# Transformer layers with self-attention, cross-attention and top-two expert routing

A Trainium2 kernel in raw Bass, and a series of changes to it. Each change is traced through the code, then its result is given.

The kernel runs phases of `Fori` trips, and `Loop` keeps one instruction list per engine. `do` and `dma` return tokens that count increments of a line's semaphore (1 for compute, 16 for a DMA), and `wait` turns tokens into semaphore waits; a `Buffer` holds the tokens of its writers in `ready` and those that allow reuse in `free`. For attention, `project_parts` splits a projection into three parts on scalar and vector, `send_parts` stores them to a DRAM scratch from sync, and `stack_parts` loads them back as 96 stacked rows. `attend` takes row maxima from those rows, `shift_rows` puts the negated maxima into three further rows of `qs`, and `key_major` then forms shifted scores on tensor and their exponentials on scalar. Two lanes of sequences are interleaved in the lists, each with its own `Work`.

## The inputs

The reference program's inputs, by name, type and shape:

~~~text
x: float32 [16, 256, 256]
ctx_1024: float32 [16, 77, 256]
mask_1x1xSxS_ik0: int32 [1, 1, 256, 256]
L0_xattn_mq_w: float32 [16, 256, 16]
L0_xattn_mq_b: float32 [16, 16]
L0_xattn_mk_w: float32 [16, 256, 16]
L0_xattn_mk_b: float32 [16, 16]
L0_xattn_mv_w: float32 [16, 256, 16]
L0_xattn_mv_b: float32 [16, 16]
L0_xattn_m_proj_w: float32 [256, 256]
L0_xattn_m_proj_b: float32 [256]
L0_xattn_cq_w: float32 [16, 256, 16]
L0_xattn_cq_b: float32 [16, 16]
L0_xattn_ck_w: float32 [16, 256, 16]
L0_xattn_ck_b: float32 [16, 16]
L0_xattn_cv_w: float32 [16, 256, 16]
L0_xattn_cv_b: float32 [16, 16]
L0_xattn_c_proj_w: float32 [256, 256]
L0_xattn_c_proj_b: float32 [256]
L0_xattn_f_w1: float32 [256, 1024]
L0_xattn_f_b1: float32 [1024]
L0_xattn_f_w2: float32 [1024, 256]
L0_xattn_f_b2: float32 [256]
L0_xattn_ln1_g: float32 [256]
L0_xattn_ln1_b: float32 [256]
L0_xattn_ln2_g: float32 [256]
L0_xattn_ln2_b: float32 [256]
L0_xattn_ln3_g: float32 [256]
L0_xattn_ln3_b: float32 [256]
L1_xattn_sa_wq: float32 [256, 256]
L1_xattn_sa_bq: float32 [256]
L1_xattn_sa_wk: float32 [256, 256]
L1_xattn_sa_bk: float32 [256]
L1_xattn_sa_wv: float32 [256, 256]
L1_xattn_sa_bv: float32 [256]
L1_xattn_sa_wo: float32 [256, 256]
L1_xattn_sa_bo: float32 [256]
L1_xattn_ca_wq: float32 [256, 256]
L1_xattn_ca_bq: float32 [256]
L1_xattn_ca_wk: float32 [256, 256]
L1_xattn_ca_bk: float32 [256]
L1_xattn_ca_wv: float32 [256, 256]
L1_xattn_ca_bv: float32 [256]
L1_xattn_ca_wo: float32 [256, 256]
L1_xattn_ca_bo: float32 [256]
L1_xattn_ln1_g: float32 [256]
L1_xattn_ln1_b: float32 [256]
L1_xattn_ln2_g: float32 [256]
L1_xattn_ln2_b: float32 [256]
L1_xattn_ln3_g: float32 [256]
L1_xattn_ln3_b: float32 [256]
L1_xattn_router_w: float32 [256, 8]
L1_xattn_router_b: float32 [8]
L1_xattn_e_w1: float32 [8, 256, 1024]
L1_xattn_e_b1: float32 [8, 1024]
L1_xattn_e_w2: float32 [8, 1024, 256]
L1_xattn_e_b2: float32 [8, 256]
L2_xattn_sa_wq: float32 [256, 256]
L2_xattn_sa_bq: float32 [256]
L2_xattn_sa_wk: float32 [256, 256]
L2_xattn_sa_bk: float32 [256]
L2_xattn_sa_wv: float32 [256, 256]
L2_xattn_sa_bv: float32 [256]
L2_xattn_sa_wo: float32 [256, 256]
L2_xattn_sa_bo: float32 [256]
L2_xattn_ca_wq: float32 [256, 256]
L2_xattn_ca_bq: float32 [256]
L2_xattn_ca_wk: float32 [256, 256]
L2_xattn_ca_bk: float32 [256]
L2_xattn_ca_wv: float32 [256, 256]
L2_xattn_ca_bv: float32 [256]
L2_xattn_ca_wo: float32 [256, 256]
L2_xattn_ca_bo: float32 [256]
L2_xattn_ff_w1: float32 [1024, 256]
L2_xattn_ff_b1: float32 [1024]
L2_xattn_ff_w2: float32 [256, 1024]
L2_xattn_ff_b2: float32 [256]
L2_xattn_ln1_g: float32 [256]
L2_xattn_ln1_b: float32 [256]
L2_xattn_ln2_g: float32 [256]
L2_xattn_ln2_b: float32 [256]
L2_xattn_ln3_g: float32 [256]
L2_xattn_ln3_b: float32 [256]
L3_xattn_Wq: float32 [256, 256]
L3_xattn_bq: float32 [256]
L3_xattn_Wk: float32 [256, 256]
L3_xattn_bk: float32 [256]
L3_xattn_Wv: float32 [256, 256]
L3_xattn_bv: float32 [256]
L3_xattn_Wo: float32 [256, 256]
L3_xattn_ln_gamma: float32 [256]
L3_xattn_ln_beta: float32 [256]
~~~

## The kernel

This version passes the check below. Parts that the changes do not touch are left out, as marked.

~~~python
from contextlib import ExitStack
import numpy as np
import concourse.bass as bass
import concourse.mybir as mybir
F32, BF16 = mybir.dt.float32, mybir.dt.bfloat16
I32, U32 = mybir.dt.int32, mybir.dt.uint32
ALU = mybir.AluOpType
ACT = mybir.ActivationFunctionType
AX = mybir.AxisListType
P = 128
B, S, D = 16, 256, 256
H, HD = 16, 16
C = 77
FF, E = 1024, 8
LANES = 2
NB = 2 * LANES
TRIPS = B // NB
KT = D // P
FT = FF // P
QT = S // P
NPART = 3
STACK = 6 * HD
EPS = 1e-5
GROUP = S
UNROLL = 2
GROUPS = -(-(2 * B * S // GROUP + E) // UNROLL) * UNROLL
SW = 10.5
LEAD = 12.0
NEG = -float(2 ** 100)
SCALE = HD ** -0.5
class Token:
    def __init__(self, line, k, back=0):
        self.line, self.k, self.back = line, k, back
    @property
    def prev(self):
        return Token(self.line, self.k, 1)
class Late:
    def __init__(self):
        self.tokens = ()
class Line:
    def __init__(self, sem, step, ahead):
        self.sem, self.step, self.ahead, self.n = sem, step, ahead, 0
    def count(self):
        self.n += 1
        return Token(self, self.n)
class Loop:
    ENGINES = ("sync", "tensor", "scalar", "vector", "gpsimd")
    def __init__(self, nc, ctx, name, trips):
        self.nc, self.ctx, self.name, self.trips = nc, ctx, name, trips
        self.queue = {e: [] for e in self.ENGINES}
        self.before = []
        self.lines = {}
        self.owner = {}
        self.carrier = {e: ctx.enter_context(nc.semaphore(f"{name}_{e}_waits")) for e in self.ENGINES}
    def line(self, name, owner, step):
        if name not in self.lines:
            sem = self.ctx.enter_context(self.nc.semaphore(f"{self.name}_{name}"))
            self.lines[name] = Line(sem, step, not (owner == "gpsimd" and step == 16))
            self.owner[name] = owner
        return self.lines[name]
    def do(self, engine, emit):
        line = self.line(f"{engine}_done", engine, 1)
        self.queue[engine].append(("do", emit, line))
        return line.count()
    def quiet(self, engine, emit):
        self.queue[engine].append(("do", emit, None))
    def dma(self, engine, stream, emit):
        line = self.line(f"dma_{stream}", engine, 16)
        self.queue[engine].append(("do", emit, line))
        return line.count()
    def dma_ahead(self, stream, emit):
        name = f"dma_{stream}"
        if name not in self.lines:
            self.line(name, "gpsimd", 16).ahead = True
        line = self.lines[name]
        self.queue["gpsimd"].append(("next", emit, line))
        self.before.append(("next", emit, line))
        return line.count()
    def wait_ahead(self, token):
        self.queue["gpsimd"].append(("wait", (token,), True))
        self.before.append(("wait", token, None))
    def wait(self, engine, *tokens, alone=None):
        self.queue[engine].append(("wait", tokens, engine in ("sync", "gpsimd") if alone is None else alone))
    def emit(self, block):
        for engine in self.ENGINES:
            getter = {"sync": block.sync, "tensor": block.tensor, "scalar": block.scalar,
                      "vector": block.vector, "gpsimd": block.gpsimd}[engine]
            getter(lambda eng, engine=engine: self.run(engine, eng))
    def run(self, engine, eng):
# ... lines 90 to 99 left out
        with eng.Fori(0, self.trips) as i:
# ... lines 101 to 103 left out
            for kind, what, line in self.queue[engine]:
                if kind != "wait":
                    ins = what(following if kind == "next" else i)
                    if line is not None:
                        ins.then_inc(line.sem, line.step)
                    continue
                for t in flat(what):
                    assert t.line.ahead or not t.back
                    level = t.k + (t.line.n if t.line.ahead and not t.back else 0)
                    if seen.get(id(t.line), -1) >= level:
                        continue
# ... lines 115 to 121 left out
def flat(tokens):
    for t in tokens:
        if isinstance(t, Token):
            yield t
        elif isinstance(t, Late):
            yield from (x.prev for x in flat(t.tokens))
        else:
            yield from flat(t)
class Buffer:
    def __init__(self, ap):
        self.ap, self.ready, self.carried = ap, (), Late()
        self.free = (self.carried,)
    def written(self, *tokens):
        self.ready, self.free = tokens, ()
    def read(self, *tokens):
        self.free += tokens
    def close(self):
        self.carried.tokens = () if self.free == (self.carried,) else self.free
class View:
    def __init__(self, base, ap):
        self.base, self.ap = base, ap
    @property
    def free(self):
        return self.base.free
    @property
    def ready(self):
        return self.base.ready
    def written(self, *tokens):
        self.base.written(*tokens)
    def read(self, *tokens):
        self.base.read(*tokens)
class Ring:
    def __init__(self, aps):
        self.buffers, self.at = [Buffer(ap) for ap in aps], 0
    def next(self):
        self.at += 1
        return self.buffers[(self.at - 1) % len(self.buffers)]
def whole(handle):
    return handle[tuple(slice(None) for _ in handle.shape)]
class Work:
    def __init__(self, nc, ctx, name, loop, tiles, psum_of=None):
        self.nc, self.ctx, self.name, self.loop = nc, ctx, name, loop
        self.nt, self.t = tiles, tiles * P
        self.all = []
        if psum_of is not None:
            self.sc, self.pj = psum_of.sc, psum_of.pj
            self.pv = self.psum("pv", [1])
    def sb(self, name, shape, dt=F32):
        return whole(self.ctx.enter_context(self.nc.sbuf_tensor(f"{self.name}_{name}", shape, dt)))
    def buffer(self, name, shape, dt=F32):
        b = Buffer(self.sb(name, shape, dt))
        self.all.append(b)
        return b
    def ring(self, name, n, shape, dt=F32):
        r = Ring([self.sb(f"{name}{k}", shape, dt) for k in range(n)])
        self.all += r.buffers
        return r
    def psum(self, name, banks, width=512):
        r = Ring([whole(self.ctx.enter_context(self.nc.psum_tensor(f"{self.name}_{name}{k}", [P, b, width], F32)))
                  for k, b in enumerate(banks)])
        self.all += r.buffers
        return r
    def close(self):
        for b in self.all:
            b.close()
def take_turns(first, second, lead):
    ready = [[0.0, 0, first], [lead, 1, second]]
    tensor_free = 0.0
    while ready:
        ready.sort(key=lambda c: c[:2])
        try:
            held, latency = next(ready[0][2])
        except StopIteration:
            ready.pop(0)
            continue
        tensor_free = max(tensor_free, ready[0][0]) + held
        ready[0][0] = tensor_free + latency
def lane(steps, w, first):
    for b in range(first, NB, LANES):
        yield from steps(w, b)
def to_features(w, x, scale=None, bias=None):
    nc, loop = w.nc, w.loop
    dst = w.xt.next()
    loop.wait("scalar", dst.free)
    puts = []
    for b in range(w.nt // QT):
        bank = w.pj.next()
        loop.wait("tensor", bank.free, x.ready)
        for k in range(KT):
            for q in range(QT):
                turned = loop.do("tensor", lambda i, b=b, k=k, q=q, bank=bank: nc.tensor.transpose(
                    bank.ap[:, 0, k * S + q * P:k * S + (q + 1) * P], x.ap[:, QT * b + q, k * P:(k + 1) * P], w.identf))
        x.read(turned)
        loop.wait("scalar", turned)
        if scale is None:
            put = loop.do("scalar", lambda i, b=b, bank=bank: nc.scalar.activation(
                dst.ap[:, :, b * S:(b + 1) * S], bank.ap[:, 0, :].rearrange("p (k t) -> p k t", k=KT), ACT.Copy))
        else:
            for k in range(KT):
                put = loop.do("scalar", lambda i, b=b, k=k, bank=bank: nc.scalar.activation(
                    dst.ap[:, k, b * S:(b + 1) * S], bank.ap[:, 0, k * S:(k + 1) * S], ACT.Identity,
                    bias=bias[:, k:k + 1], scale=scale[:, k:k + 1]))
        bank.free = (put,)
        puts.append(put)
    dst.written(*puts)
    return dst
def normalise(w, x, out):
# ... lines 229 to 237 left out
    loop.wait("gpsimd", got, rs.free)
    e = loop.do("gpsimd", lambda i: nc.gpsimd.tensor_scalar(rs.ap[:, 0, :], mv.ap[:, :, 1], EPS, None, ALU.add))
    loop.wait("gpsimd", e)
    r = loop.do("gpsimd", lambda i: nc.gpsimd.tensor_tensor(rs.ap[:, 1, :], rs.ap[:, 0, :], w.minus_half, ALU.pow))
    yield 0, 5.5
    loop.wait("vector", r, out.free)
    for t in range(w.nt):
        put = loop.do("vector", lambda i, t=t: nc.vector.tensor_scalar(
            out.ap[:, t, :], x.ap[:, t, :], mv.ap[:, t, 0:1], rs.ap[:, 1, t:t + 1], ALU.subtract, ALU.mult))
    x.read(put)
    mv.free = rs.free = (put,)
    out.written(put)
    yield 0, 1.5
def gain_and_shift(w, x, g, b):
    nc, loop = w.nc, w.loop
    over = lambda row: row.unsqueeze(1).broadcast_to([P, w.nt, D])
    loop.wait("gpsimd", x.ready, x.free)
    m = loop.do("gpsimd", lambda i: nc.gpsimd.tensor_tensor(x.ap, x.ap, over(g), ALU.mult))
    loop.wait("gpsimd", m)
    a = loop.do("gpsimd", lambda i: nc.gpsimd.tensor_tensor(x.ap, x.ap, over(b), ALU.add))
    x.written(a)
def project_parts(w, weight, bias, x, n, parts):
    nc, loop = w.nc, w.loop
    rest = w.rest
    loop.wait("scalar", parts.free)
    loop.wait("vector", rest.free)
    bank = w.pj.next()
    loop.wait("tensor", bank.free, x.ready)
    for m in range(KT):
        for k in range(KT):
            mm = loop.do("tensor", lambda i, k=k, m=m: nc.tensor.matmul(
                bank.ap[:, 0, m * n:(m + 1) * n], weight[:, k, m * P:(m + 1) * P], x.ap[:, k, 0:n],
                start=(k == 0), stop=(k == KT - 1)))
    x.read(mm)
    loop.wait("scalar", mm)
    for m in range(KT):
        p1 = loop.do("scalar", lambda i, m=m: nc.scalar.activation(
            parts.ap[:, 0, m, 0:n], bank.ap[:, 0, m * n:(m + 1) * n], ACT.Identity, bias=bias[:, m:m + 1]))
    loop.wait("vector", p1)
    for m in range(KT):
        r1 = loop.do("vector", lambda i, m=m: nc.vector.scalar_tensor_tensor(
            rest.ap[:, m, 0:n], bank.ap[:, 0, m * n:(m + 1) * n], bias[:, m:m + 1], parts.ap[:, 0, m, 0:n],
            ALU.add, ALU.subtract))
    bank.free = (r1,)
    loop.wait("scalar", r1)
    p2 = loop.do("scalar", lambda i: nc.scalar.activation(parts.ap[:, 1, :, 0:n], rest.ap[:, :, 0:n], ACT.Copy))
    loop.wait("vector", p2)
    p3 = loop.do("vector", lambda i: nc.vector.tensor_tensor(
        parts.ap[:, 2, :, 0:n], rest.ap[:, :, 0:n], parts.ap[:, 1, :, 0:n], ALU.subtract))
    rest.free = (p3,)
    parts.each = (p1, p2, p3)
    parts.written(p3)
def send_parts(w, parts, scratch, n, name):
    nc, loop = w.nc, w.loop
    put_v = scratch.ap[:, 0:D * n].rearrange("s (m p t) -> s p m t", m=KT, p=P)
    loop.wait("sync", scratch.free)
    sent = []
    for s in range(NPART):
        loop.wait("sync", parts.each[s])
        sent.append(loop.dma("sync", f"{w.name}_{name}_out{s}", lambda i, s=s: nc.sync.dma_start(
            put_v[s], parts.ap[:, s, :, 0:n])))
    parts.read(*sent)
    scratch.each = sent
    scratch.written(*sent)
def stack_parts(w, scratch, stacked, n, runs, name):
    nc, loop = w.nc, w.loop
    get_v = scratch.ap[:, 0:D * n].rearrange("s (d x) -> s d x", d=HD)
    loop.wait("sync", stacked.free)
    for first, count, same in runs:
        rows = slice(first * HD, (first + count) * HD)
        if same is None:
            src, last = get_v[0:count], count - 1
        else:
            src, last = get_v[same:same + 1].broadcast_to([count, HD, H * n]), same
        loop.wait("sync", scratch.each[last])
        back = loop.dma("sync", f"{w.name}_{name}_in", lambda i, rows=rows, src=src: nc.sync.dma_start(
            stacked.ap[rows].rearrange("r h t -> r (h t)"), src))
    scratch.free = (back,)
    stacked.written(back)
Q_RUNS = [(0, 3, 0), (3, 2, 1), (5, 1, 2)]
K_RUNS = [(5, 1, None), (3, 2, None), (0, 3, None)]
def project_values(w, weight, x, tiles, values):
    nc, loop = w.nc, w.loop
    bank = w.pj.next()
    loop.wait("tensor", bank.free, x.ready)
    for j, (at, keys) in enumerate(tiles):
        for k in range(KT):
            mm = loop.do("tensor", lambda i, j=j, at=at, keys=keys, k=k: nc.tensor.matmul(
                bank.ap[0:keys, 0, j * D:(j + 1) * D], x.ap[:, k, at:at + keys], weight[:, k, :],
                start=(k == 0), stop=(k == KT - 1)))
    x.read(mm)
    loop.wait("vector", values.free, mm)
    n, keys = len(tiles), tiles[0][1]
    put = loop.do("vector", lambda i: nc.vector.tensor_copy(
        values.ap[0:keys, 0:n, :, 0:HD],
        bank.ap[0:keys, 0, 0:n * D].rearrange("p (t h d) -> p t h d", h=H, d=HD)))
    bank.free = (put,)
    values.written(put)
def attend(w, qs, ks, values, n, causal, mask, heads_t, bv):
    nc, loop = w.nc, w.loop
    G = 2
    key_tiles = -(-n // P)
    maxima = w.maxima
    loop.wait("vector", maxima.free)
    def add_mask(ap, m):
        return loop.do("tensor", lambda i: nc.tensor.matmul(ap, w.identb, m, start=False, stop=True))
    def query_major(hp):
        bank = w.sc.next()
        loop.wait("tensor", bank.free, qs.ready, ks.ready)
        for j in range(G):
            h = G * hp + j
            off = 0
            for q in range(QT):
                m = P * (q + 1) if causal else n
                mm = loop.do("tensor", lambda i, j=j, h=h, q=q, m=m, off=off: nc.tensor.matmul(
                    bank.ap[:, j, off:off + m], qs.ap[0:STACK, h, q * P:(q + 1) * P],
                    ks.ap[0:STACK, h, 0:m], start=True, stop=(mask is None)))
                if mask is not None:
                    mo, mw = (off + q * P, P) if causal else (off, n)
                    mm = add_mask(bank.ap[:, j, mo:mo + mw], mask[0][:, q, :])
                off += m
        loop.wait("vector", mm)
        heads = slice(G * hp, G * (hp + 1))
        if causal:
            off = 0
            for q in range(QT):
                m = P * (q + 1)
                r = loop.do("vector", lambda i, q=q, m=m, off=off: nc.vector.tensor_reduce(
                    maxima.ap[:, q, heads], bank.ap[:, :, off:off + m], AX.X, ALU.max))
                off += m
        else:
            r = loop.do("vector", lambda i: nc.vector.tensor_reduce(
                maxima.ap[:, :, heads].rearrange("p q h -> p h q"),
                bank.ap[:, :, 0:QT * n].rearrange("p j (q n) -> p j q n", q=QT), AX.X, ALU.max))
        bank.free = (r,)
        return r
    def shift_rows(got_max):
        bank = w.pj.next()
        loop.wait("tensor", bank.free, got_max)
        for q in range(QT):
            tr = loop.do("tensor", lambda i, q=q: nc.tensor.transpose(
                bank.ap[0:H, 0, q * P:(q + 1) * P], maxima.ap[:, q, :], w.identf))
        maxima.free = (tr,)
        nm, rest = w.shift, w.rest.ap[0:H, 0, :]
        src = bank.ap[0:H, 0, 0:S]
        loop.wait("scalar", tr, nm.free)
        p1 = loop.do("scalar", lambda i: nc.scalar.mul(nm.ap[:, 0, :], src, -1.0))
        loop.wait("vector", p1, w.rest.free)
        r1 = loop.do("vector", lambda i: nc.vector.scalar_tensor_tensor(
            rest, src, -1.0, nm.ap[:, 0, :], ALU.mult, ALU.subtract))
        bank.free = (r1,)
        loop.wait("vector", r1)
        p2 = loop.do("vector", lambda i: nc.vector.tensor_copy(nm.ap[:, 1, :], rest))
        loop.wait("vector", p2)
        p3 = loop.do("vector", lambda i: nc.vector.tensor_tensor(nm.ap[:, 2, :], rest, nm.ap[:, 1, :], ALU.subtract))
        w.rest.free = (p3,)
        for s in range(NPART):
            loop.wait("sync", (p1, p2, p3)[s])
            back = loop.dma("sync", f"{w.name}_shift_in", lambda i, s=s: nc.sync.dma_start(
                qs.ap[STACK + s:STACK + s + 1, :, :], nm.ap[:, s, :]))
        nm.free = (back,)
        return back
    spans = []
    width = 0
    for kt in range(key_tiles):
        q0 = kt * P if causal else 0
        spans.append((min(P, n - kt * P), q0, S - q0, width))
        width += S - q0
    rows = min(P, n)
    def key_major(g, shifted):
        pr = w.prob.next()
        for hp in range(2):
            bank = w.sc.next()
            loop.wait("tensor", bank.free, shifted)
            for j in range(G):
                h = 4 * g + G * hp + j
                for kt, (kn, q0, qn, at) in enumerate(spans):
                    mm = loop.do("tensor", lambda i, bank=bank, j=j, h=h, kt=kt, kn=kn, q0=q0, qn=qn, at=at: nc.tensor.matmul(
                        bank.ap[0:kn, j, at:at + qn], ks.ap[0:STACK + NPART, h, kt * P:kt * P + kn],
                        qs.ap[0:STACK + NPART, h, q0:q0 + qn], start=True, stop=(mask is None)))
                    if mask is not None:
                        mn = P if causal else qn
                        mm = add_mask(bank.ap[:, j, at:at + mn], mask[1][:, kt, :])
            loop.wait("scalar", mm, pr.free)
            ex = loop.do("scalar", lambda i, hp=hp, bank=bank: nc.scalar.activation(
                pr.ap[0:rows, G * hp:G * (hp + 1), 0:width], bank.ap[0:rows, :, 0:width], ACT.Exp, scale=SCALE))
            bank.free = (ex,)
        pr.written(ex)
        return pr, mm
    def weigh_values(g, pr, o_bank):
        loop.wait("tensor", pr.ready, values.ready, o_bank.free)
        base = (g % 2) * S
        for kt, (kn, q0, qn, at) in enumerate(spans):
            for j in range(4):
                mm = loop.do("tensor", lambda i, j=j, kt=kt, kn=kn, q0=q0, qn=qn, at=at: nc.tensor.matmul(
                    o_bank.ap[32 * j:32 * j + 32, 0, base + q0:base + S],
                    values.ap[0:kn, kt, 4 * g + j, :], pr.ap[0:kn, j, at:at + qn],
                    start=(kt == 0), stop=(kt == key_tiles - 1), tile_position=(0, 32 * j)))
        pr.free = (mm,)
        return mm
    for hp in range(H // G):
        got_max = query_major(hp)
        yield (1.0, 0.3) if n > P else (0.5, 0.4)
    shifted = shift_rows(got_max)
    yield 0.4, 6.5
    pending, raws = None, []
    for g in range(H // 4 + 1):
        if g < H // 4:
            pr, scored = key_major(g, shifted)
            yield (2.0, 0) if n > P else (0.9, 0.7)
        if pending is not None:
            if (g - 1) % 2 == 0:
                o_bank = w.pv.next()
            mm = weigh_values(g - 1, pending, o_bank)
            if (g - 1) % 2 == 1:
                raw = w.raw.next()
                loop.wait("vector", mm, raw.free)
                ev = loop.do("vector", lambda i, raw=raw, o_bank=o_bank: nc.vector.tensor_copy(
                    raw.ap, o_bank.ap[:, 0, :]))
                raw.written(ev)
                o_bank.free = (ev,)
                raws.append(raw)
            yield 0.8, 0
        pending = pr
    qs.free = ks.free = (scored,)
    values.free = (mm,)
    yield 0, 1
    normed = w.normed
    loop.wait("vector", normed.free)
    for q in range(QT):
# ... lines 468 to 476 left out
        rc = loop.do("vector", lambda i, q=q, per_head=per_head: nc.vector.reciprocal(
            w.recip[:, q, :], per_head[:, :, HD]))
        loop.wait("vector", rc)
        mu = loop.do("vector", lambda i, per_head=per_head, q=q: nc.vector.tensor_tensor(
            normed.ap[:, q, :].rearrange("p (h c) -> p h c", c=HD), per_head[:, :, 0:HD],
            w.recip[:, q, :].unsqueeze(2).broadcast_to([P, H, HD]), ALU.mult))
        bank.free = (mu,)
    for raw in raws:
# ... lines 485 to 488 left out
    for q in range(QT):
        for k in range(KT):
            tr = loop.do("tensor", lambda i, q=q, k=k, bank=bank: nc.tensor.transpose(
                bank.ap[:, 0, k * S + q * P:k * S + (q + 1) * P], normed.ap[:, q, k * P:(k + 1) * P], w.identf))
    normed.free = (tr,)
    loop.wait("scalar", tr, heads_t.free)
    for k in range(KT):
        put = loop.do("scalar", lambda i, k=k, bank=bank: nc.scalar.activation(
            heads_t.ap[:, k, :], bank.ap[:, 0, k * S:(k + 1) * S], ACT.Identity, bias=bv[:, k:k + 1]))
    bank.free = (put,)
    heads_t.written(put)
    yield 0.9, 1.3
def project_out(w, weight, heads_t, residual, x):
# ... lines 502 to 504 left out
    for a in range(0, w.nt, 2):
# ... lines 506 to 516 left out
        bank.free = (put,)
    heads_t.read(mm)
    residual.read(put)
    x.written(put)
    yield 0.85 * kt, 0.3
def add_bias(w, x, row, out):
    nc, loop = w.nc, w.loop
    loop.wait("gpsimd", x.ready, out.free)
    put = loop.do("gpsimd", lambda i: nc.gpsimd.tensor_tensor(
        out.ap, x.ap, row.unsqueeze(1).broadcast_to([P, w.nt, D]), ALU.add))
    x.read(put)
    out.written(put)
def feed_forward(w, w1, b1, w2, xt, residual, x):
    nc, loop = w.nc, w.loop
    hid = w.hidden
    loop.wait("scalar", hid.free)
    for f0 in range(0, FT, 2):
        bank = w.pj.next()
        loop.wait("tensor", bank.free, xt.ready)
        for f in (f0, f0 + 1):
            for k in range(KT):
                mm = loop.do("tensor", lambda i, f=f, k=k, bank=bank: nc.tensor.matmul(
                    bank.ap[:, 0, (f % 2) * S:(f % 2 + 1) * S], w1[:, k, f * P:(f + 1) * P], xt.ap[:, k, :],
                    start=(k == 0), stop=(k == KT - 1)))
        loop.wait("scalar", mm)
        for f in (f0, f0 + 1):
# ... lines 543 to 545 left out
        yield 1.7, 0
    xt.read(mm)
    hid.written(put)
    yield from project_out(w, w2, hid, residual, x)
def route(w, rw, rb, xt, pick):
# ... lines 551 to 554 left out
    for t in range(w.nt):
        for k in range(KT):
            mm = loop.do("tensor", lambda i, t=t, k=k: nc.tensor.matmul(
                bank.ap[:, 0, t * E:(t + 1) * E], xt.ap[:, k, t * P:(t + 1) * P], rw[:, k, :],
                start=(k == 0), stop=(k == KT - 1)))
    xt.read(mm)
    logit, prob = r["logit"], r["prob"]
    per_tile = lambda a: a.unsqueeze(2).broadcast_to([P, w.nt, E])
    def v(emit, *waits):
        loop.wait("vector", *waits)
        return loop.do("vector", emit)
    a = v(lambda i: nc.vector.tensor_tensor(
        logit, bank.ap[:, 0, 0:w.nt * E].rearrange("p (t e) -> p t e", e=E),
        rb.unsqueeze(1).broadcast_to([P, w.nt, E]), ALU.add), mm)
    bank.free = (a,)
    a = v(lambda i: nc.vector.tensor_reduce(r["max"], logit, AX.X, ALU.max), a)
# ... lines 571 to 587 left out
    yield 0, 4
    a = v(lambda i: nc.vector.tensor_scalar(r["one_e2"], r["e2"], 1.0, None, ALU.add), e)
    a = v(lambda i: nc.vector.reciprocal(pick.ap[:, :, 2], r["one_e2"]), a)
    a = v(lambda i: nc.vector.tensor_tensor(pick.ap[:, :, 3], r["e2"], pick.ap[:, :, 2], ALU.mult), a)
    pick.written(a)
def chain(engine, sem):
    count = [0]
    def link(ins):
        count[0] += 1
        ins.then_inc(sem, 1)
        engine.wait_ge(sem, count[0])
    return link
def place_pairs(nc, ctx, a, pick_dram, rows_dram, owner_dram):
    def sb(name, shape, dt=F32):
        return whole(ctx.enter_context(nc.sbuf_tensor("place_" + name, shape, dt)))
# ... lines 603 to 618 left out
    within = whole(ctx.enter_context(nc.psum_tensor("place_within", [P, n_tiles * E], F32)))
    sums = whole(ctx.enter_context(nc.psum_tensor("place_sums", [P, n_tiles * E], F32)))
    by_tile = lambda ap: ap.rearrange("p (t e) -> p t e", e=E)
    with nc.semaphore("place_loaded") as loaded, nc.semaphore("place_member") as member_done, \
            nc.semaphore("place_summed") as summed, nc.semaphore("place_chain") as steps_done, \
            nc.semaphore("place_rows") as rows_done, nc.Block() as block:
        @block.sync
        def _(eng):
            loads = [(pick.rearrange("p (n q) c -> p n (q c)", q=QT), pick_dram.rearrange("n p q c -> p n (q c)")),
                     (before, a["before"]), (ones, a["ones"]), (iota_e, a["iota"].partition_broadcast(P)),
                     (steps, a["steps"].partition_broadcast(P)), (group_no, a["group_no"].partition_broadcast(1))]
            for dst, src in loads:
                eng.dma_start(dst, src).then_inc(loaded, 16)
            eng.wait_ge(loaded, 16 * len(loads))
            eng.wait_ge(rows_done, 1)
            eng.dma_start(rows_dram.rearrange("t p s -> p t s"), rows_u).then_inc(loaded, 16)
            eng.dma_start(owner_dram, owner_i).then_inc(loaded, 16)
            eng.wait_ge(loaded, 16 * (len(loads) + 2))
        @block.tensor
        def _(eng):
            eng.wait_ge(member_done, 1)
            eng.matmul(within, before, member.rearrange("p t e -> p (t e)"), start=True, stop=True)
            eng.matmul(sums, ones, member.rearrange("p t e -> p (t e)"), start=True, stop=True).then_inc(summed, 1)
        @block.vector
        def _(eng):
            link = chain(eng, steps_done)
            eng.wait_ge(loaded, 16 * 6)
            for k in range(2):
                link(eng.tensor_tensor(chosen[k], iota_e.unsqueeze(1).broadcast_to([P, n_tiles, E]),
                                       pick[:, :, k:k + 1].broadcast_to([P, n_tiles, E]), ALU.is_equal))
            eng.tensor_tensor(member, chosen[0], chosen[1], ALU.add).then_inc(member_done, 1)
            eng.wait_ge(summed, 1)
# ... lines 651 to 659 left out
            upto = scan[at]
            link(eng.tensor_tensor(over, upto[:, n_tiles - 1, :].unsqueeze(2).broadcast_to([P, E, S // 16]),
                                   steps.unsqueeze(1).broadcast_to([P, E, S // 16]), ALU.is_gt))
            link(eng.tensor_reduce(groups, over, AX.X, ALU.add))
            link(eng.tensor_copy(ends[0], groups))
            last, stride = 0, 1
            while stride < E:
                x, y = ends[last], ends[1 - last]
                link(eng.tensor_copy(y[:, 0:stride], x[:, 0:stride]))
                link(eng.tensor_tensor(y[:, stride:E], x[:, stride:E], x[:, 0:E - stride], ALU.add))
                last, stride = 1 - last, 2 * stride
            end = ends[last]
            link(eng.tensor_tensor(base, end, groups, ALU.subtract))
            link(eng.tensor_scalar(base, base, float(GROUP), None, ALU.mult))
            link(eng.tensor_tensor(row, upto, total, ALU.subtract))
            link(eng.tensor_tensor(row, row, base.unsqueeze(1).broadcast_to([P, n_tiles, E]), ALU.add))
            link(eng.tensor_tensor(row, by_tile(within), row, ALU.add))
            for k in range(2):
                link(eng.tensor_tensor(hit, chosen[k], row, ALU.mult))
                link(eng.tensor_reduce(rows_f[:, :, k], hit, AX.X, ALU.add))
            link(eng.tensor_copy(rows_u, rows_f))
            link(eng.tensor_tensor(passed, end[0:1, 0:E - 1].unsqueeze(1).broadcast_to([1, GROUPS, E - 1]),
                                   group_no.unsqueeze(2).broadcast_to([1, GROUPS, E - 1]), ALU.is_le))
            link(eng.tensor_reduce(owner_f, passed, AX.X, ALU.add))
            eng.tensor_copy(owner_i, owner_f).then_inc(rows_done, 1)
def spread_pairs(nc, ctx, x_dram, rows_dram, sorted_dram):
    many = 8
    rows = [whole(ctx.enter_context(nc.sbuf_tensor(f"spread_rows{t}", [P, 2], U32))) for t in range(many)]
    x = whole(ctx.enter_context(nc.sbuf_tensor("spread_x", [P, many, D], F32)))
    x_v = x_dram.rearrange("(i m) (q p) d -> i p (m q) d", m=many // QT, p=P)
    trips = B * QT // many
    with nc.semaphore("spread_loaded") as loaded, nc.semaphore("spread_sent") as sent, \
            nc.semaphore("spread_waits") as waits, nc.Block() as block:
        @block.gpsimd
        def _(eng):
            with eng.Fori(0, trips) as i:
# ... lines 696 to 700 left out
                for t in range(many):
                    for k in range(2):
                        eng.indirect_dma_start(
                            sorted_dram, bass.IndirectOffsetOnAxis(ap=rows[t][:, k:k + 1], axis=0),
                            x[:, t, :], None).then_inc(sent, 16)
                eng.wait_ge(sent, (i + 1) * (32 * many))
class Constants:
    def __init__(self, nc, ctx, name):
        self.nc, self.ctx, self.name, self.loads, self.fills = nc, ctx, name, [], []
    def sb(self, name, shape, dt=F32):
        return whole(self.ctx.enter_context(self.nc.sbuf_tensor(f"{self.name}_{name}", shape, dt)))
    def weight(self, name, src):
        rows, cols = src.shape
        t = self.sb(name, [P, rows // P, cols])
        self.loads.append((t[:, :, :], src.rearrange("(k p) n -> p k n", p=P)))
        return t
    def load(self, name, shape, src, dt=F32):
        t = self.sb(name, shape, dt)
        self.loads.append((t[tuple(slice(None) for _ in shape)], src))
        return t
    def fill(self, ap, value):
        self.fills.append((ap, value))
    def emit(self):
        nc = self.nc
        with nc.semaphore(f"{self.name}_loaded") as loaded, nc.semaphore(f"{self.name}_filled") as filled, \
                nc.Block() as block:
            @block.sync
            def _(eng):
                for dst, src in self.loads:
                    eng.dma_start(dst, src).then_inc(loaded, 16)
                eng.wait_ge(loaded, 16 * len(self.loads))
            @block.gpsimd
            def _(eng):
                for k, (ap, value) in enumerate(self.fills):
                    eng.memset(ap, value).then_inc(filled, 1)
                    eng.wait_ge(filled, k + 1)
                eng.wait_ge(filled, len(self.fills))
def common_psum(w):
    w.sc = w.psum("scores", [2, 2])
    w.pj = w.psum("project", [1, 1])
# ... lines 741 to 768 left out
def norm_buffers(w):
    w.ln_stats = w.buffer("ln_stats", [P, w.nt, 6])
    w.ln_moments = w.buffer("ln_moments", [P, w.nt, 2])
    w.ln_rstd = w.buffer("ln_rstd", [P, 2, w.nt])
# ... lines 773 to 787 left out
def context_operands(w, wt):
    project_parts(w, wt["k"], wt["biases"][1], w.ctx_t, C, w.parts_k)
    send_parts(w, w.parts_k, w.c_dram, C, "c")
    project_values(w, wt["v"], w.ctx_t, [(0, C)], w.ctx_values)
    stack_parts(w, w.c_dram, w.ctx_ks, C, K_RUNS, "c")
def cross_attention(w, wt, xt, heads_t):
    q_bias, _, v_bias = wt["biases"]
    project_parts(w, wt["q"], q_bias, xt, S, w.parts_q)
    send_parts(w, w.parts_q, w.q_dram, S, "q")
    stack_parts(w, w.q_dram, w.qs, S, Q_RUNS, "q")
    yield 1.7, 14
    yield from attend(w, w.qs, w.ctx_ks, w.ctx_values, C, False, None, heads_t, v_bias)
def attention_layer(w, wt, kind, xt, x, mask=None, causal=False, following=None):
    if wt["out_bias"] is not None:
        residual = w.tok.next()
# ... lines 803 to 812 left out
def pre_norm(w, x, gain, shift):
    xn = w.tok.next()
    yield from normalise(w, x, xn)
    xt = to_features(w, xn, gain, shift)
    yield 0.9, 1.2
    return xt
def post_norm_into(w, x, out, gain, shift):
    yield from normalise(w, x, out)
    gain_and_shift(w, out, gain, shift)
    yield 0, 2
def post_norm(w, x, gain, shift):
    out = w.tok.next()
    yield from post_norm_into(w, x, out, gain, shift)
    return out
def fetch(w, buf, stream, ahead, emit):
    loop = w.loop
    loop.wait("gpsimd", buf.free)
    if ahead:
        buf.written(loop.dma_ahead(f"{w.name}_{stream}_ahead", emit))
        buf.first.tokens = buf.ready
    else:
        buf.written(loop.dma("gpsimd", f"{w.name}_{stream}", emit))
def loaded_ahead(buf):
    buf.first = Late()
    buf.ready = (buf.first,)
def next_sequence(b):
    return (b + LANES, False) if b + LANES < NB else (b % LANES, True)
def fetch_tokens(w, src, b):
    at, ahead = next_sequence(b)
    fetch(w, w.loaded, "x", ahead, lambda i: w.nc.gpsimd.dma_start(w.loaded.ap, src(at)(i)))
def fetch_context(w, ctx_t, b):
    at, ahead = next_sequence(b)
    fetch(w, w.ctx_t, "ctx", ahead, lambda i: w.nc.gpsimd.dma_start(w.ctx_t.ap, ctx_t(at)(i)))
def store(w, x, dst, name):
    nc, loop = w.nc, w.loop
    loop.wait("sync", x.ready)
    x.read(loop.dma("sync", f"{w.name}_{name}", lambda i: nc.sync.dma_start(dst(i), x.ap)))
def sequence(ap, b):
    v = ap.rearrange("(i b) (q p) d -> i b p q d", b=NB, p=P)
    return lambda i: v[i, b]
def pairs(ap):
    v = ap.rearrange("(i b) (q p) d -> i p (b q) d", b=NB, p=P)
    return lambda i: v[i]
def by_feature(c, name, packed, at, n):
    return packed[:, at:at + n]
def build(nc, a, out):
    def scratch(name, shape, dt=F32):
        return nc.dram_tensor(name, shape, dt, kind="Internal").ap()
# ... lines 861 to 872 left out
    def common(c):
        packed = c.load("columns", [P, len(COLUMNS)], cols)
        column = lambda name: packed[:, COLUMNS.index((name, 0)):COLUMNS.index((name, 0)) + sum(n == name for n, _ in COLUMNS)]
        identf = c.load("identity", [P, P], a["identity"])
        return column, identf
    def row(c, name):
        r = c.load("row_" + name, [P, D], rows[ROWS.index(name)].partition_broadcast(P))
        return r[:, :]
    def attention_weights(c, column, layer, at, names, bias_names, out_bias):
        wt = {k: c.weight(f"{layer}_{at}_{k}", a[n]) for k, n in zip("qkvo", names)}
        wt["biases"] = [column(n) for n in bias_names]
        wt["out_bias"] = row(c, out_bias) if out_bias else None
        return wt
# ... lines 886 to 901 left out
    with ExitStack() as ctx:
# ... lines 903 to 929 left out
        with nc.semaphore("sorted_cleared") as cleared, nc.Block() as block:
            @block.vector
            def _(eng):
                eng.tensor_copy(works[0].identb, works[0].identf)
                eng.tensor_copy(mask_b[:, :, :], causal_f[:, :, :])
            @block.sync
            def _(eng):
                rows_each = GROUPS * GROUP // P
                eng.dma_start(sorted_dram.rearrange("(p r) d -> p r d", p=P),
                              zeros[:, :].unsqueeze(1).broadcast_to([P, rows_each, D])).then_inc(cleared, 16)
                eng.wait_ge(cleared, 16)
        mask = (Diagonal(mask_b[:, 0, :]), Diagonal(mask_b[:, 1, :]))
# ... lines 942 to 976 left out
    with ExitStack() as ctx:
# ... lines 978 to 998 left out
        def load(g):
            w1, w2, b1, b2, x = w1s.next(), w2s.next(), b1s.next(), b2s.next(), xs.next()
            def w1_load(i):
                expert[g] = nc.sync.value_load(owner[0:1, bass.ds(i * UNROLL + g, 1)], min_val=0, max_val=E - 1)
                return nc.sync.dma_start(w1.ap, w1_v[expert[g]])
            loop.wait("sync", w1.free, w2.free, b1.free, b2.free, x.free)
            w1.written(loop.dma("sync", f"w1_{g}", w1_load))
            x.written(loop.dma("sync", f"x_{g}", lambda i: nc.sync.dma_start(x.ap, in_v[i, g])))
# ... lines 1007 to 1060 left out
    with ExitStack() as ctx:
# ... lines 1062 to 1081 left out
        with nc.semaphore("mask_f_done") as mask_f_done, nc.semaphore("mask_turned") as mask_turned, nc.Block() as block:
            mask_bank = shared.pj.buffers[0].ap
            @block.vector
            def _(eng):
                eng.tensor_copy(works[0].identb, works[0].identf)
                eng.tensor_scalar(mask_f[:, :, :], mask_i[:, :, :], 0.0, NEG, ALU.is_equal, ALU.mult).then_inc(mask_f_done, 1)
                eng.wait_ge(mask_f_done, 1)
                eng.tensor_copy(mask_q[:, :, :], mask_f[:, :, :])
                eng.wait_ge(mask_turned, 1)
                eng.tensor_copy(mask_k[:, :, :], mask_bank[:, 0, :].rearrange("p (k q) -> p k q", k=QT))
            @block.tensor
            def _(eng):
                eng.wait_ge(mask_f_done, 1)
                for k in range(QT):
                    for q in range(QT):
                        ins = eng.transpose(mask_bank[:, 0, k * S + q * P:k * S + (q + 1) * P],
                                            mask_f[:, q, k * P:(k + 1) * P], works[0].identf)
                ins.then_inc(mask_turned, 1)
# ... lines 1100 to 1175 left out
    def __init__(self, tile):
        self.tile = tile
    def __getitem__(self, _):
        return self.tile
_VECTORS = (["L0_xattn_ln1_g", "L0_xattn_ln1_b", "L0_xattn_ln2_g", "L0_xattn_ln2_b", "L0_xattn_ln3_g",
# ... lines 1181 to 1184 left out
_TURNED = [n for n in _VECTORS if n[-2:] in ("bq", "bk") or n[-3:-1] == "q_" or n[-4:] in ("mq_b", "mk_b", "cq_b", "ck_b")]
_SIZES = {"L0_xattn_f_b1": FF, "L2_xattn_ff_b1": FF}
COLUMNS = [(n, k) for n in _VECTORS for k in range(_SIZES.get(n, D) // P)]
ROWS = (["L0_xattn_m_proj_b", "L0_xattn_c_proj_b", "L0_xattn_f_b2", "L2_xattn_ff_b2",
# ... lines 1189 to 1191 left out
def kernel(**inputs):
# ... lines 1193 to 1230 left out
    ins = {n: nc.dram_tensor(f"in_{n}", x.shape, mybir.dt.from_np(x.dtype), kind="ExternalInput").ap()
           for n, x in arrays.items()}
    out = nc.dram_tensor("out", (B, S, D), F32, kind="ExternalOutput").ap()
# ... lines 1234 to 1237 left out
~~~

## The check

Each version is built for the chip and then run in the instruction-level simulator with its race detector on. The run must end, and the outputs must be finite and agree with the reference within bounds. A version can fail by a data race (a PSUM bank conflict among them), a semaphore race, a deadlock, NaN or inf, wrong values, a read of memory that it has not written, or a refusal by the build. The simulator fills memory that was never written with NaN and refuses most reads of bytes that still belong to an earlier tile.

## Change 1, to the kernel above

~~~diff
--- before.py
+++ after.py
@@ -302,14 +302,13 @@
 def stack_parts(w, scratch, stacked, n, runs, name):
     nc, loop = w.nc, w.loop
     get_v = scratch.ap[:, 0:D * n].rearrange("s (d x) -> s d x", d=HD)
-    loop.wait("sync", stacked.free)
+    loop.wait("sync", scratch.ready, stacked.free)
     for first, count, same in runs:
         rows = slice(first * HD, (first + count) * HD)
         if same is None:
-            src, last = get_v[0:count], count - 1
+            src = get_v[0:count]
         else:
-            src, last = get_v[same:same + 1].broadcast_to([count, HD, H * n]), same
-        loop.wait("sync", scratch.each[last])
+            src = get_v[same:same + 1].broadcast_to([count, HD, H * n])
         back = loop.dma("sync", f"{w.name}_{name}_in", lambda i, rows=rows, src=src: nc.sync.dma_start(
             stacked.ap[rows].rearrange("r h t -> r (h t)"), src))
     scratch.free = (back,)
~~~

In stack_parts, the wait on scratch.each[last] before each run is replaced by one wait on scratch.ready, placed with the stacked.free wait ahead of the loop. Two things are to be checked: whether scratch.ready covers every DMA of send_parts that writes the scratch bytes the runs read, and whether sync can reach that earlier, wider wait without any engine waiting in a cycle.

`send_parts` issues `NPART` = 3 stores, each on its own stream `{w.name}_{name}_out{s}`, and ends with `scratch.written(*sent)`, so `scratch.ready` is the tuple of all three tokens. Store `s` fills `put_v[s]`, both feature halves of part `s`, and together they fill the 3 × `D * n` elements under `get_v`. `flat` unpacks the tuple, so sync waits for a full 16 on each of three semaphores before the first run. The runs read parts 0 to 2 and nothing else, so all their bytes have landed.

The stores stand ahead of this wait in sync's list, because `cross_attention` and `context_operands` call `send_parts` first. They need `p1`, `p2` and `p3`: `r1` waits for `p1`, `p2` for `r1`, `p3` for `p2`, all on scalar and vector, and none waits for a `back` of this call. `stacked.written(back)` publishes only the last run's token, and the last run of `Q_RUNS` and of `K_RUNS` already had `last` = 2. Consumers therefore depend on nothing new, and no circle closes.

Verdict: it passes the check.

Result: the version passed the check.

## Change 2, on top of change 1

~~~diff
--- before.py
+++ after.py
@@ -285,24 +285,20 @@
     p3 = loop.do("vector", lambda i: nc.vector.tensor_tensor(
         parts.ap[:, 2, :, 0:n], rest.ap[:, :, 0:n], parts.ap[:, 1, :, 0:n], ALU.subtract))
     rest.free = (p3,)
-    parts.each = (p1, p2, p3)
     parts.written(p3)
 def send_parts(w, parts, scratch, n, name):
     nc, loop = w.nc, w.loop
-    put_v = scratch.ap[:, 0:D * n].rearrange("s (m p t) -> s p m t", m=KT, p=P)
-    loop.wait("sync", scratch.free)
-    sent = []
-    for s in range(NPART):
-        loop.wait("sync", parts.each[s])
-        sent.append(loop.dma("sync", f"{w.name}_{name}_out{s}", lambda i, s=s: nc.sync.dma_start(
-            put_v[s], parts.ap[:, s, :, 0:n])))
-    parts.read(*sent)
-    scratch.each = sent
-    scratch.written(*sent)
+    put_v = scratch.ap[:, 0:D * n].rearrange("s (m p t) -> m p s t", m=KT, p=P)
+    loop.wait("sync", parts.ready, scratch.free)
+    for m in range(KT):
+        out = loop.dma("sync", f"{w.name}_{name}_out", lambda i, m=m: nc.sync.dma_start(
+            put_v[m], parts.ap[:, :, m, 0:n]))
+    parts.read(out)
+    scratch.written(out)
 def stack_parts(w, scratch, stacked, n, runs, name):
     nc, loop = w.nc, w.loop
     get_v = scratch.ap[:, 0:D * n].rearrange("s (d x) -> s d x", d=HD)
-    loop.wait("sync", scratch.ready, stacked.free)
+    loop.wait("sync", stacked.free)
     for first, count, same in runs:
         rows = slice(first * HD, (first + count) * HD)
         if same is None:
@@ -314,7 +310,7 @@
     scratch.free = (back,)
     stacked.written(back)
 Q_RUNS = [(0, 3, 0), (3, 2, 1), (5, 1, 2)]
-K_RUNS = [(5, 1, None), (3, 2, None), (0, 3, None)]
+K_RUNS = [(0, 3, None), (3, 2, None), (5, 1, None)]
 def project_values(w, weight, x, tiles, values):
     nc, loop = w.nc, w.loop
     bank = w.pj.next()
@@ -390,11 +386,14 @@
         loop.wait("vector", p2)
         p3 = loop.do("vector", lambda i: nc.vector.tensor_tensor(nm.ap[:, 2, :], rest, nm.ap[:, 1, :], ALU.subtract))
         w.rest.free = (p3,)
-        for s in range(NPART):
-            loop.wait("sync", (p1, p2, p3)[s])
-            back = loop.dma("sync", f"{w.name}_shift_in", lambda i, s=s: nc.sync.dma_start(
-                qs.ap[STACK + s:STACK + s + 1, :, :], nm.ap[:, s, :]))
-        nm.free = (back,)
+        loop.wait("sync", p3, w.shift_dram.free)
+        out = loop.dma("sync", f"{w.name}_shift_out", lambda i: nc.sync.dma_start(
+            w.shift_dram.ap.rearrange("s h t -> h s t"), nm.ap))
+        nm.free = (out,)
+        loop.wait("sync", out)
+        back = loop.dma("sync", f"{w.name}_shift_in", lambda i: nc.sync.dma_start(
+            qs.ap[STACK:STACK + NPART, :, :], w.shift_dram.ap))
+        w.shift_dram.free = (back,)
         return back
     spans = []
     width = 0
~~~

The change sends parts in two DMAs on one semaphore, limits stack_parts's up-front wait to stacked.free, reverses K_RUNS, and routes the shift rows through w.shift_dram. Two things are to be checked: whether each load in stack_parts is issued only after the send_parts DMAs filling scratch have landed, and whether the load into qs.ap reads w.shift_dram only after its store has landed.

`cross_attention` calls `send_parts` and then `stack_parts` on `w.q_dram`. With `n` = 256, store `m` writes 128 × 256 = 32768 elements of each part, at `m` × 32768. The run `(0, 3, 0)` reads `get_v[0:1]`, all 65536 elements of part 0, so it reads what both stores wrote. The one wait between those stores and this run is `loop.wait("sync", stacked.free)`, and `attend` leaves `qs.free = ks.free = (scored,)`: that token counts matmuls which read the operand earlier, not the 32 increments of the two stores. `scratch.ready` holds `out`, yet neither function waits for it.

Stores and load share the sync queue, but the Trainium skill's "DMA: Bandwidth & Descriptors" says that a DMA reading what an earlier one writes is not ordered by their queue; only the completion semaphore does that. The load can fetch part 0 of `w.q_dram` before the first store has landed.

In `shift_rows`, `loop.wait("sync", out)` stands between the store to `w.shift_dram` and the load from it, so that place is ordered. The race is the scratch load in `stack_parts`.

Verdict: it fails with a data race.

Result: the version failed with a data race.

~~~text
RaceCondition: Single-core race (core 0)
READ(q_parts0) without proper synchronization with prior op WRITE(q_parts0) that updates a_dma_a0_q_out to 272, but this READ only waited on a_dma_a0_q_out >= 256. Both are SDMA packets (numbered per (queue, engine) ring, over the whole run, in the order their producers registered them): prior is packets on HWDGE queue of SP (qSPDynamicHW) engines 0,1,2,3,4,5,6,7,8,9,10,11,12,13,14,15 (#34 on engine 0); current is packets on HWDGE queue of SP (qSPDynamicHW) engines 0,1,2 (#38 on engine 0): the two DMAs spray these bytes over their engines differently (or the simulator does not know which engin [cut]
[cut]
~~~

## Change 3, on top of change 1

~~~diff
--- before.py
+++ after.py
@@ -285,20 +285,16 @@
     p3 = loop.do("vector", lambda i: nc.vector.tensor_tensor(
         parts.ap[:, 2, :, 0:n], rest.ap[:, :, 0:n], parts.ap[:, 1, :, 0:n], ALU.subtract))
     rest.free = (p3,)
-    parts.each = (p1, p2, p3)
     parts.written(p3)
 def send_parts(w, parts, scratch, n, name):
     nc, loop = w.nc, w.loop
-    put_v = scratch.ap[:, 0:D * n].rearrange("s (m p t) -> s p m t", m=KT, p=P)
-    loop.wait("sync", scratch.free)
-    sent = []
-    for s in range(NPART):
-        loop.wait("sync", parts.each[s])
-        sent.append(loop.dma("sync", f"{w.name}_{name}_out{s}", lambda i, s=s: nc.sync.dma_start(
-            put_v[s], parts.ap[:, s, :, 0:n])))
-    parts.read(*sent)
-    scratch.each = sent
-    scratch.written(*sent)
+    put_v = scratch.ap[:, 0:D * n].rearrange("s (m p t) -> m p s t", m=KT, p=P)
+    loop.wait("sync", parts.ready, scratch.free)
+    for m in range(KT):
+        out = loop.dma("sync", f"{w.name}_{name}_out", lambda i, m=m: nc.sync.dma_start(
+            put_v[m], parts.ap[:, :, m, 0:n]))
+    parts.read(out)
+    scratch.written(out)
 def stack_parts(w, scratch, stacked, n, runs, name):
     nc, loop = w.nc, w.loop
     get_v = scratch.ap[:, 0:D * n].rearrange("s (d x) -> s d x", d=HD)
@@ -314,7 +310,7 @@
     scratch.free = (back,)
     stacked.written(back)
 Q_RUNS = [(0, 3, 0), (3, 2, 1), (5, 1, 2)]
-K_RUNS = [(5, 1, None), (3, 2, None), (0, 3, None)]
+K_RUNS = [(0, 3, None), (3, 2, None), (5, 1, None)]
 def project_values(w, weight, x, tiles, values):
     nc, loop = w.nc, w.loop
     bank = w.pj.next()
~~~

send_parts now issues one DMA per feature half on a single semaphore after parts.ready, in place of one per part on three semaphores, and K_RUNS is reversed. Two things are to be checked: whether the last out token, held in scratch.ready, implies that both halves have landed, and whether parts.ready, which holds only p3, implies that the writes behind p1 and p2 are complete.

The two stores count on one stream, 16 each, and `scratch.written(out)` keeps the second token. Its level is the sum of everything issued on that stream so far, 32 above the count at the start of the call. `stack_parts` puts `loop.wait("sync", scratch.ready, stacked.free)` into the same list before any later store on that stream, so only both stores in full can reach the level. The store for `m` moves `parts.ap[:, :, m, 0:n]`, [128, 3, n], to `put_v[m]`, also [128, 3, n], at offset `m` × 128 × n of each part. Both halves of every part are in place when the runs start. `K_RUNS` fills rows 0–47, 48–79 and 80–95 in the other order; these are disjoint, and the last `back` counts all three.

`parts.ready` is `(p3,)`. Vector waits for `p1` before `r1`, scalar waits for `r1` before `p2`, and vector waits for `p2` before `p3`. The count of `p3` can rise only after `p1` and `p2` have completed, so both stores read three finished parts.

Verdict: it passes the check.

Result: the version passed the check.

## Change 4, to the kernel above

~~~diff
--- before.py
+++ after.py
@@ -391,11 +391,14 @@
         loop.wait("vector", p2)
         p3 = loop.do("vector", lambda i: nc.vector.tensor_tensor(nm.ap[:, 2, :], rest, nm.ap[:, 1, :], ALU.subtract))
         w.rest.free = (p3,)
-        for s in range(NPART):
-            loop.wait("sync", (p1, p2, p3)[s])
-            back = loop.dma("sync", f"{w.name}_shift_in", lambda i, s=s: nc.sync.dma_start(
-                qs.ap[STACK + s:STACK + s + 1, :, :], nm.ap[:, s, :]))
-        nm.free = (back,)
+        loop.wait("sync", p3, w.shift_dram.free)
+        out = loop.dma("sync", f"{w.name}_shift_out", lambda i: nc.sync.dma_start(
+            w.shift_dram.ap.rearrange("s h t -> h s t"), nm.ap))
+        nm.free = (out,)
+        loop.wait("sync", out)
+        back = loop.dma("sync", f"{w.name}_shift_in", lambda i: nc.sync.dma_start(
+            qs.ap[STACK:STACK + NPART, :, :], w.shift_dram.ap))
+        w.shift_dram.free = (back,)
         return back
     spans = []
     width = 0
~~~

In shift_rows, the three per-part DMAs from nm.ap into qs.ap are replaced by one store to w.shift_dram and one load of its three rows. Two things are to be checked: whether waiting on p3 alone orders the store after the writes behind p1 and p2, and whether w.shift_dram is written, read and reused in order, within a pass and across loop trips.

Scalar writes `nm.ap[:, 0, :]` as `p1`, and vector waits for `p1` before `r1`. Vector then waits for `r1`, writes `nm.ap[:, 1, :]` as `p2`, waits for `p2` and writes `nm.ap[:, 2, :]` as `p3`. The increment of `p3` therefore follows completion of all three writes, and `loop.wait("sync", p3, w.shift_dram.free)` holds the store until then. `nm.free = (out,)` makes the next `p1` wait until that store has read `nm`.

Within a pass, one store counts 16 on `shift_out`, `loop.wait("sync", out)` takes the full count, and only then does the load read the 3 × 16 × 256 elements. A later store waits for `w.shift_dram.free`, which is `(back,)`. Across trips the order also follows from tensor: `key_major` waits for `shifted`, which is `back`, and the next trip's `tr` stands behind it. The Trainium skill's "TensorE: Matmul & The Clock Gate" states that matmuls start and complete in program order. `p1` needs `tr`, `p3` needs `p1`, and the store needs `p3`, so it cannot overtake the previous load.

Verdict: it passes the check.

Result: the version passed the check.

## Change 5, to the kernel above

~~~diff
--- before.py
+++ after.py
@@ -294,11 +294,11 @@
     sent = []
     for s in range(NPART):
         loop.wait("sync", parts.each[s])
-        sent.append(loop.dma("sync", f"{w.name}_{name}_out{s}", lambda i, s=s: nc.sync.dma_start(
+        sent.append(loop.dma("sync", f"{w.name}_{name}_out", lambda i, s=s: nc.sync.dma_start(
             put_v[s], parts.ap[:, s, :, 0:n])))
-    parts.read(*sent)
+    parts.read(sent[-1])
     scratch.each = sent
-    scratch.written(*sent)
+    scratch.written(sent[-1])
 def stack_parts(w, scratch, stacked, n, runs, name):
     nc, loop = w.nc, w.loop
     get_v = scratch.ap[:, 0:D * n].rearrange("s (d x) -> s d x", d=HD)
~~~

The three DMAs of send_parts now share one semaphore stream, and parts.read and scratch.written record only the last token. Two things are to be checked: whether sent[-1] alone stands for the completion of all three DMAs, and whether each scratch.each[last] wait in stack_parts, at its count on the shared semaphore, implies that the parts its run reads have landed.

The three stores take consecutive tokens on `{w.name}_{name}_out`, 16 increments each, so `sent[-1]` stands 48 above the start of the call. In `cross_attention` the next store of `w.parts_q` needs a new `p1`, and scalar writes that only after `loop.wait("scalar", parts.free)`, which is `sent[-1]`. No later store can supply any of the 48, so `sent[-1]` does stand for all three.

Sync waits for `p1`, `p2` and `p3` and issues all three stores before it reaches `stack_parts`; none of those waits concerns the landing of these stores. The first run of `Q_RUNS`, `(0, 3, 0)`, has `last` = 0 and waits for `scratch.each[0]`, only 16 above the start, while 48 are on their way. Each store has 128 rows outermost and spreads over 16 engines, each adding 1. Eight engines that finish parts 0 and 1 give 16 while the other eight have landed nothing of part 0. The Trainium skill's "DMA: Bandwidth & Descriptors" warns of this for DMAs in flight on one semaphore. The wait on the `q_out` semaphore no longer identifies part 0, and a chip could load stale rows.

Verdict: it fails with a semaphore race.

Result: the version failed with a semaphore race.

~~~text
SemaphoreRace: SP (I-233) waits for semaphore $112 a_dma_a0_q_out >= 400, which can be met by SP (I-190) (incremented it to 400) and also by SP (I-202) (incremented it to 432): on hardware the wait may pass after either.
~~~
